# A change to a kernel

A Trainium2 kernel in raw Bass. Each change is traced through the code before it is run; then its result is given, and at the end why.

## The inputs

From the reference program:

~~~python
kernel_name = 'mk_xattn_ffn_d2_seqx_r8_9a4541'
~~~

The reference program's inputs, by name, type and shape:

~~~text
x: float32 [8, 128, 512]
ctx_4096: float32 [8, 128, 512]
mask_BxSxS2_bk0: bool [8, 128, 128]
mask_1x1xSxS2_bk0: bool [1, 1, 128, 128]
L0_xattn_position_bias: float32 [32, 128, 128]
L0_xattn_ln_weight: float32 [512]
L0_xattn_w_q: float32 [4096, 512]
L0_xattn_w_k: float32 [4096, 512]
L0_xattn_w_v: float32 [4096, 512]
L0_xattn_w_out: float32 [512, 4096]
L0_ffn_w_gate: float32 [1376, 512]
L0_ffn_b_gate: float32 [1376]
L0_ffn_w_up: float32 [1376, 512]
L0_ffn_b_up: float32 [1376]
L0_ffn_w_down: float32 [512, 1376]
L0_ffn_b_down: float32 [512]
L1_xattn_Wq: float32 [512, 4096]
L1_xattn_Wk: float32 [512, 1024]
L1_xattn_Wv: float32 [512, 1024]
L1_xattn_Wo: float32 [4096, 512]
L1_ffn_lora_A: float32 [8, 16, 512]
L1_ffn_lora_B: float32 [8, 512, 16]
L1_ffn_W: float32 [512, 512]
L1_ffn_bias: float32 [512]
L1_ffn_lora_weights: float32 [8]
~~~

## The kernel

This version passes the check below. Parts that the changes do not touch are left out, as marked.

~~~python
from contextlib import ExitStack
import numpy as np
import concourse.bass as bass
from concourse import mybir
F32 = mybir.dt.float32
F32R = mybir.dt.float32r
U8 = mybir.dt.uint8
ALU = mybir.AluOpType
ACT = mybir.ActivationFunctionType
AX_X = mybir.AxisListType.X
P = 128
B = 8
D = 512
DC = D // P
# ... lines 15 to 28 left out
LOGIT_CAP = 30.0
ATTN_MULT = 0.08838834764831845
# ... lines 31 to 40 left out
class Core:
    KINDS = ("A", "B", "V", "O")
    def __init__(self, nc, ctx):
        self.nc, self.ctx = nc, ctx
        self.banks = ctx.enter_context(nc.psum_tensor("banks", [P, 8, 512], F32))
        self.resid = self.sb(ctx, "resid", [P, B, D], F32)
# ... lines 47 to 50 left out
        self.wt = {k: self.pair(ctx, "wt" + k, [P, WEIGHTS]) for k in self.KINDS}
        self.stats = self.sb(ctx, "stats", [P, B, 6])
        self.moments = self.sb(ctx, "moments", [P, B, 2])
        self.var_eps = self.sb(ctx, "var_eps", [P, B])
        self.rstd = self.sb(ctx, "rstd", [P, B])
# ... lines 56 to 64 left out
class Early:
    def __init__(self, core, tag, names, loads):
        self.core, self.loads = core, loads
# ... lines 68 to 75 left out
    def split_hi(self, act, used=None):
        for kind, name, src, n in self.loads:
# ... lines 78 to 80 left out
            self.core.nc.scalar.copy(self.core.wt[kind][0][:, 0:n], self.core.raw[kind][:, 0:n])\
                .then_inc(self.w_hi[name], 1)
    def split_lo(self, pool, kinds=None):
        for kind, name, src, n in self.loads:
# ... lines 85 to 87 left out
            pool.tensor_tensor(self.core.wt[kind][1][:, 0:n], self.core.raw[kind][:, 0:n],
                               f32(self.core.wt[kind][0][:, 0:n]), ALU.subtract).then_inc(self.w_lo[name], 1)
class Norm:
    BANK = 4
    def __init__(self, core, tag, row, complete, banks_free=None):
        self.core, self.row_src, self.complete, self.banks_free = core, row, complete, banks_free
# ... lines 94 to 106 left out
    def statistics(self, dve, b):
        core = self.core
        dve.wait_ge(self.complete[0], self.complete[1] + b + 1)
        dve.bn_stats(core.stats[:, b, :], core.resid[:, b, :]).then_inc(self.stats_done, 1)
    def mean_and_variance(self, dve, b):
        dve.wait_ge(self.stats_done, b + 1)
        dve.bn_aggr(self.core.moments[:, b, :], self.core.stats[:, b, :]).then_inc(self.moments_done, 1)
    def reciprocal_std(self, pool, b):
        core = self.core
        one = slice(b, b + 1)
        pool.wait_ge(self.moments_done, b + 1)
        pool.tensor_scalar(core.var_eps[:, one], core.moments[:, b, 1:2], EPS, None, ALU.add).then_inc(self.var_ready, 1)
        pool.wait_ge(self.var_ready, b + 1)
        pool.tensor_tensor(core.rstd[:, one], core.var_eps[:, one], core.power[:, one], ALU.pow)\
            .then_inc(self.rstd_ready, 1)
    def add_rows(self, pool):
        core = self.core
        pool.wait_ge(self.row_in, DMA)
        for b in range(B):
            pool.tensor_tensor(core.resid[:, b, :], core.resid[:, b, :], core.row[:, :], ALU.add)\
                .then_inc(self.row_added, 1)
    def scale(self, dve, b):
        core = self.core
# ... lines 130 to 132 left out
        dve.tensor_scalar(core.normed[:, b % 2, :], core.resid[:, b, :], core.moments[:, b, 0:1],
                          core.rstd[:, b:b + 1], ALU.subtract, ALU.mult).then_inc(self.normed_ready, 1)
    def turn(self, pe, b):
        core = self.core
# ... lines 137 to 146 left out
    def high(self, act, b):
        act.wait_ge(self.turned, b + 1)
        self.core.nc.scalar.copy(self.core.xT[0][:, :, tok(b)], self.bank(b)).then_inc(self.hi_ready, 1)
    def low(self, dve, b):
        dve.wait_ge(self.hi_ready, b + 1)
        xT = self.core.xT
        dve.tensor_tensor(xT[1][:, :, tok(b)], self.bank(b), f32(xT[0][:, :, tok(b)]), ALU.subtract)\
# ... lines 154 to 161 left out
    def weave_vector(self, dve, step):
        for b in range(B + 4):
# ... lines 164 to 169 left out
            if 1 <= b <= B:
                self.scale(dve, b - 1)
            if b < B:
                self.mean_and_variance(dve, b)
    def weave_scalar(self, act):
        for b in range(B):
            self.high(act, b)
# ... lines 177 to 185 left out
def cross_attention_phase(core, io, norm_row, after):
    nc = core.nc
    resid, xT, cT, ident, banks = core.resid, core.xT, core.cT, core.ident, core.banks
    with ExitStack() as ctx:
        sb, pair, sem = core.sb, core.pair, core.sem
        raw, wt = core.raw, core.wt
# ... lines 192 to 206 left out
        scale = sb(ctx, "s_scale", [P, B])
        twice = sb(ctx, "s_twice", [P, B])
        mean_scaled = sb(ctx, "s_mean_scaled", [P, B])
# ... lines 210 to 234 left out
        twice_steps = sem("s_twice_steps")
        twice_ready = sem("s_twice_ready")
        bias_loaded = sem("x_bias_loaded")
        mask_in = sem("x_mask_in")
        hidden_added = sem("x_hidden_added")
        mask_ready = sem("x_mask_ready")
        some_ready = sem("x_some_ready")
        biased_ready = sem("x_biased_ready")
        proj_ready = sem("x_proj_ready")
        proj_free = sem("x_proj_free")
        scores_ready = sem("x_scores_ready")
        logits_ready = sem("x_logits_ready")
        top_ready = sem("x_top_ready")
        exp_done = sem("x_exp_done")
        raw_inv = sem("x_raw_inv")
        inv_ready = sem("x_inv_ready")
        probs_ready = sem("x_probs_ready")
        turned = sem("x_turned")
        pT_ready = sem("x_pT_ready")
        pv_ready = sem("x_pv_ready")
        att_hi = sem("x_att_hi")
        att_lo = sem("x_att_lo")
        PER = 20
# ... lines 258 to 263 stand in the diff
            if isinstance(g, int) and g == PAIRS:
                return PER * g - 8 + n
            return PER * g + (4 if is_last(g) else -4) + n
        def seq_v(g, n):
            return PER * g + (-4 if is_last(g) else 4) + n
        def seq_b(g, n):
            return PER * g + (0 if is_last(g) else 8) + n
        norm = Norm(core, "n1", norm_row, (proj_free, seq_out(PAIRS, 0)), (att_lo, 4 * PAIRS))
        def x_bank(b):
            return banks[:, 4 + b % 4, :].rearrange("p (c t) -> p c t", c=DC)
        def half_of(which):
            return slice(which * DC * P, (which + 1) * DC * P)
        def wqk(kind, hl, which, c):
            return wt[kind][hl][:, (which * DC + c) * P:(which * DC + c + 1) * P]
        def loop(engine, body):
            with engine.Fori(1, PAIRS - 1) as g:
                body(g, False, False)
            body(PAIRS - 1, False, True)
        with nc.Block() as block:
            @block.sync
            def _(sp):
                def load(kind, g, first=False):
                    if not first:
                        sp.wait_ge(w_hi[kind], g)
                        sp.wait_ge(w_lo[kind], g)
                    src = io["w" + kind]
                    sp.dma_start(raw[kind][:, :], src[bass.ds(g, 1), :, :].rearrange("o p n -> p (o n)"))\
                        .then_inc(raw_in[kind], DMA)
                def bias(g, first=False):
                    if not first:
                        sp.wait_ge(biased_ready, 2 * g)
                    sp.dma_start(bias_in[:, :, :],
                                 io["bias"][bass.ds(g, 1)].rearrange("o h q k -> q (o h) k")).then_inc(bias_loaded, DMA)
                def key_half(kind):
                    sp.dma_start(raw[kind][:, half_of(1)], io["w" + kind][0, :, half_of(1)]).then_inc(key_in[kind], DMA)
                def query_half(kind):
# ... lines 300 to 308 stand in the diff
                def x_load(n):
                    sp.dma_start(resid[:, 2 * n:2 * n + 2, :], x4[:, 2 * n:2 * n + 2, :]).then_inc(x_in[n], DMA)
                key_half("A")
                for c in range(DC):
                    sp.dma_start(ctx_raw[c], c4[:, c, :]).then_inc(ctx_in[c], DMA)
                key_half("B")
                x_load(0)
                sp.dma_start(ln_w[:, :], io["ln_w"].partition_broadcast(P)).then_inc(ln_in, DMA)
                sp.dma_start(ident[:, :], io["ident"]).then_inc(ident_in, DMA)
                x_load(1)
                load("V", 0, True)
                x_load(2)
                x_load(3)
                query_half("A")
                query_half("B")
                sp.dma_start(mask8[:, :, :], io["mask"].rearrange("b q k -> q b k")).then_inc(mask_in, DMA)
                bias(0, True)
                load("O", 0, True)
                sp.wait_ge(centred_ready, B)
                norm.load_row(sp)
                loop(sp, body)
                after.load(sp, {k: ((w_hi[k], PAIRS), (w_lo[k], PAIRS)) for k in core.KINDS})
            @block.tensor
            def _(pe):
# ... lines 333 to 335 left out
                def qk(kind, seq, n):
# ... lines 337 to 339 left out
                    for c in range(DC):
                        mm = product(pe, banks[:, n, :], (wqk(kind, 0, which, c), wqk(kind, 1, which, c)),
                                     [s[:, c, half * HALF:(half + 1) * HALF] for s in src], c == 0, c == DC - 1)
                    mm.then_inc(proj_ready, 1)
                def values(g):
                    pe.wait_ge(w_hi["V"], g + 1)
                    pe.wait_ge(w_lo["V"], g + 1)
                    for n in range(4):
                        values_of(n, seq_v(g, n))
                def values_of(n, seq):
                    bank_free(seq)
                    for t in range(2):
                        b = 2 * n + t
                        for c in range(DC):
                            mm = product(pe, banks[:, n, t * 256:(t + 1) * 256], [s[:, c, tok(b)] for s in cT],
                                         [w[:, c * 256:(c + 1) * 256] for w in wt["V"]], c == 0, c == DC - 1)
                    mm.then_inc(proj_ready, 1)
# ... lines 357 to 385 left out
                def output_batch(g, b):
                    if b % HB == 0:
                        pe.wait_ge(att_lo, 4 * g + b // HB - 1)
                    bank_free(seq_out(g, b))
                    for h in range(2):
                        mm = product(pe, banks[:, b % PROJ_BANKS, :], [s[:, h, tok(b)] for s in att],
                                     [w[:, h * D:(h + 1) * D] for w in wt["O"]], h == 0, h == 1)
                    mm.then_inc(proj_ready, 1)
                def key_chunk(kind, first_bank, c):
                    for half in range(2):
                        x = [s[:, c, half * HALF:(half + 1) * HALF] for s in cT]
                        mm = product(pe, banks[:, first_bank + half, :], (wqk(kind, 0, 1, c), wqk(kind, 1, 1, c)),
                                     x, c == 0, c == DC - 1)
                        if c == DC - 1:
                            mm.then_inc(proj_ready, 1)
                def query(kind, seq, half):
                    bank_free(seq)
                    for c in range(DC):
                        mm = product(pe, banks[:, seq % PROJ_BANKS, :], (wqk(kind, 0, 0, c), wqk(kind, 1, 0, c)),
                                     [s[:, c, half * HALF:(half + 1) * HALF] for s in xT], c == 0, c == DC - 1)
                    mm.then_inc(proj_ready, 1)
                def turn_x(b):
                    pe.wait_ge(x_scaled, b + 1)
                    if b >= 4:
                        pe.wait_ge(x_lo, b - 3)
# ... lines 411 to 418 stand in the diff
                        pe.wait_ge(ctx_lo, c + 1)
                        key_chunk("A", K_A0, c)
                    pe.wait_ge(key_hi["B"], 1)
                    pe.wait_ge(key_lo["B"], 1)
                    for c in range(DC):
                        key_chunk("B", K_B0, c)
                    pe.wait_ge(ident_in, DMA)
# ... lines 426 to 434 stand in the diff
                    pe.wait_ge(x_lo, 4)
                    query("A", Q_A0, 0)
                    pe.wait_ge(x_lo, B)
                    query("A", Q_A0 + 1, 1)
                    scores(0, 0, Q_A0, 0, True)
                    query("B", Q_B0, 0)
                    scores(0, 1, Q_A0 + 1, 0, True)
                    query("B", Q_B0 + 1, 1)
                    turn(0, 0, True)
                    scores(1, 0, Q_B0, 1)
                    turn(0, 1, True)
                    scores(1, 1, Q_B0 + 1, 1)
                    pv(0, 0, 0, 0)
                    pv(0, 1, 0, 0)
                def body(g, first, last):
                    a, bb = 2 * g, 2 * g + 1
                    pe.wait_ge(w_hi["A"], g + 1)
                    pe.wait_ge(w_lo["A"], g + 1)
                    qk("A", seq_a(g, 0), 0)
                    qk("A", seq_a(g, 1), 1)
                    qk("A", seq_a(g, 2), 2)
                    turn(a - 1, 0)
                    qk("A", seq_a(g, 3), 3)
# ... lines 458 to 462 left out
                    if not last:
# ... lines 464 to 473 left out
                    for half in range(2):
                        if not last:
                            pv(a, half, 0, g)
                        scores(bb, half, seq_b(g, 2 + half), 1)
                    if last:
# ... lines 479 to 492 left out
            def _(act):
                def exps(n, j):
                    act.wait_ge(top_ready, 2 * n + j + 1)
                    for i in range(HB):
                        b = HB * j + i
                        e = nc.scalar.activation(probs[:, b, :], probs[:, b, :], ACT.Exp, bias=top[:, b:b + 1],
# ... lines 499 to 509 left out
                def weights(kind, g, used=None):
                    act.wait_ge(raw_in[kind], DMA * (g + 1))
                    if used is not None:
                        act.wait_ge(proj_ready, used + 1)
                    nc.scalar.copy(wt[kind][0][:, :], raw[kind][:, :]).then_inc(w_hi[kind], 1)
                def key_half(kind):
                    act.wait_ge(key_in[kind], DMA)
                    nc.scalar.copy(wt[kind][0][:, half_of(1)], raw[kind][:, half_of(1)]).then_inc(key_hi[kind], 1)
                def query_half(kind):
                    act.wait_ge(raw_in[kind], DMA)
                    nc.scalar.copy(wt[kind][0][:, half_of(0)], raw[kind][:, half_of(0)]).then_inc(w_hi[kind], 1)
                def context(c):
                    act.wait_ge(ctx_in[c], DMA)
                    nc.scalar.copy(cT[0][:, c, :], ctx_raw[c]).then_inc(ctx_hi, 1)
                def keep(dst, seq):
                    act.wait_ge(proj_ready, seq + 1)
                    nc.scalar.copy(dst, banks[:, seq % PROJ_BANKS, :]).then_inc(proj_free, 1)
                def keep_values(n):
                    keep(v[:, 2 * n:2 * n + 2, :].rearrange("p b f -> p (b f)"), V0 + n)
                def scale_x(b):
                    act.wait_ge(scale_ready, b // 2 + 1)
                    act.wait_ge(centred_ready, b + 1)
                    nc.scalar.activation(centred[:, b % 4, :], centred[:, b % 4, :], ACT.Copy,
                                         scale=scale[:, b:b + 1]).then_inc(x_scaled, 1)
# ... lines 534 to 554 stand in the diff
                        if n == 1:
                            query_half("A")
# ... lines 557 to 564 stand in the diff
                    weights("O", 0)
                    probs_turned(0, 0, True)
                    probs_turned(0, 1, True)
                    attn_hi(0, 0, 0)
                    attn_hi(0, 1, 0)
                    weights("V", 1, V0 + 3)
                    weights("B", 1, Q_B0 + 1)
                def body(g, first, last):
                    a = 2 * g
                    exps(a - 1, 0)
                    exps(a - 1, 1)
                    probs_turned(a - 1, 0)
                    probs_turned(a - 1, 1)
                    attn_hi(a - 1, 0, 1)
                    attn_hi(a - 1, 1, 1)
                    exps(a, 0)
                    exps(a, 1)
                    if not last:
                        weights("A", g + 1, seq_a(g, 3))
                        weights("O", g, seq_out(g, 7))
                    probs_turned(a, 0)
                    probs_turned(a, 1)
                    if not last:
# ... lines 588 to 590 left out
                        weights("V", g + 1, seq_v(g, 3))
                        weights("B", g + 1, seq_b(g, 3))
# ... lines 593 to 597 left out
                used = {"A": (proj_ready, seq_a(PAIRS - 1, 3) + 1), "V": (proj_ready, seq_v(PAIRS - 1, 3) + 1)}
                after.split_hi(act, used)
                weights("O", PAIRS - 1, seq_out(PAIRS - 1, 7))
# ... lines 601 to 608 left out
            def _(dve):
# ... lines 610 to 620 left out
                def inverse(n, j):
                    dve.wait_ge(exp_done, 2 * n + j + 1)
                    part = slice(HB * j, HB * (j + 1))
                    dve.reciprocal(inv[:, part], total[:, part]).then_inc(raw_inv, 1)
                    dve.wait_ge(raw_inv, 2 * n + j + 1)
                    dve.tensor_tensor(inv[:, part], inv[:, part], some[:, part], ALU.mult).then_inc(inv_ready, 1)
                def low(dst, src, hi, done):
                    dve.tensor_tensor(dst, src, f32(hi), ALU.subtract).then_inc(done, 1)
                def keep(dst, bank, seq):
                    dve.wait_ge(proj_ready, seq + 1)
                    dve.tensor_copy(dst, banks[:, bank, :]).then_inc(proj_free, 1)
                def qk(seq, n, head, slot):
                    if n == 0:
                        dve.wait_ge(scores_ready, 2 * head)
                    cut = slice((n % 2) * HALF, (n % 2 + 1) * HALF)
                    keep(q[:, cut] if n < 2 else k_[:, slot, cut], n, seq)
                def query(seq, half, head):
                    if head:
                        dve.wait_ge(scores_ready, 2 * head + half - 1)
                    keep(q[:, half * HALF:(half + 1) * HALF], seq % PROJ_BANKS, seq)
                def attn_lo(n, j, slot):
                    dve.wait_ge(att_hi, 2 * n + j + 1)
                    cut = slice(j * HALF, (j + 1) * HALF)
                    low(att[1][:, slot, cut], banks[:, TURN_BANK + j, :], att[0][:, slot, cut], att_lo)
                def output(g):
                    for b in range(B):
                        output_batch(g, b)
                def output_batch(g, b):
# ... lines 649 to 658 stand in the diff
                        .then_inc(ctx_lo, 1)
                def statistics(n):
                    dve.wait_ge(x_in[n], DMA)
                    for b in (2 * n, 2 * n + 1):
                        dve.bn_stats(core.stats[:, b, :], resid[:, b, :]).then_inc(stats_done, 1)
                    for b in (2 * n, 2 * n + 1):
                        dve.wait_ge(stats_done, b + 1)
                        dve.bn_aggr(core.moments[:, b, :], core.stats[:, b, :]).then_inc(moments_done, 1)
                def centre(b):
                    dve.wait_ge(moments_done, b + 1)
                    if b >= 4:
                        dve.wait_ge(x_turned, b - 3)
                    dve.scalar_tensor_tensor(centred[:, b % 4, :], resid[:, b, :], core.moments[:, b, 0:1], ln_w[:, :],
                                             ALU.subtract, ALU.mult).then_inc(centred_ready, 1)
                def x_low(b):
                    dve.wait_ge(x_hi, b + 1)
                    low(xT[1][:, :, tok(b)], x_bank(b), xT[0][:, :, tok(b)], x_lo)
                def start():
                    context(0)
                    context(1)
                    context(2)
                    context(3)
                    statistics(0)
                    dve.wait_ge(ln_in, DMA)
                    centre(0)
                    centre(1)
                    for n in range(1, 4):
                        statistics(n)
                        if n > 1:
                            x_low(2 * n - 4)
                        centre(2 * n)
                        if n > 1:
                            x_low(2 * n - 3)
                        centre(2 * n + 1)
                    for b in range(4, B):
                        x_low(b)
                    dve.wait_ge(mask_in, DMA)
                    dve.tensor_reduce(some[:, :], mask8[:, :, :], AX_X, ALU.max).then_inc(some_ready, 1)
                    dve.wait_ge(some_ready, 1)
                    dve.wait_ge(proj_free, Q_A0)
# ... lines 699 to 715 stand in the diff
                    a = 2 * g
                    logits(a - 1, 0)
                    logits(a - 1, 1)
                    inverse(a - 1, 0)
                    qk(seq_a(g, 0), 0, a, 0)
                    inverse(a - 1, 1)
                    for n in range(1, 4):
                        qk(seq_a(g, n), n, a, 0)
                    logits(a, 0)
                    attn_lo(a - 1, 0, 1)
                    logits(a, 1)
                    attn_lo(a - 1, 1, 1)
                    inverse(a, 0)
                    inverse(a, 1)
                    if not last:
                        output(g)
                    for n in range(4):
                        if n == 0:
                            dve.wait_ge(pv_ready, 4 * g)
                        keep(v[:, 2 * n:2 * n + 2, :].rearrange("p b f -> p (b f)"), n, seq_v(g, n))
                    for n in range(4):
                        qk(seq_b(g, n), n, a + 1, 1)
                    if not last:
# ... lines 739 to 741 left out
                dve.wait_ge(hidden_added, B)
# ... lines 743 to 746 left out
                inverse(tail, 0)
                inverse(tail, 1)
# ... lines 749 to 755 left out
            def _(pool):
                def weights(kind, g):
                    pool.wait_ge(w_hi[kind], g + 1)
                    pool.tensor_tensor(wt[kind][1][:, :], raw[kind][:, :], f32(wt[kind][0][:, :]), ALU.subtract)\
                        .then_inc(w_lo[kind], 1)
                def bias(n, slot, first=False):
                    pool.wait_ge(bias_loaded, 8 * (n - slot) + DMA)
                    if not first:
                        pool.wait_ge(top_ready, 2 * n)
                    row = bias_in[:, slot, :].unsqueeze(1).to_broadcast([P, B, P])
                    pool.tensor_tensor(biased[:, :, :], mask[:, :, :], row, ALU.add).then_inc(biased_ready, 1)
                def normalise(n, j):
                    pool.wait_ge(inv_ready, 2 * n + j + 1)
                    part = slice(HB * j, HB * (j + 1))
                    rows = inv[:, part].unsqueeze(2).to_broadcast([P, HB, P])
                    pool.tensor_tensor(probs[:, part, :], probs[:, part, :], rows, ALU.mult).then_inc(probs_ready, 1)
                def key_half(kind):
                    pool.wait_ge(key_hi[kind], 1)
                    pool.tensor_tensor(wt[kind][1][:, half_of(1)], raw[kind][:, half_of(1)], f32(wt[kind][0][:, half_of(1)]),
                                       ALU.subtract).then_inc(key_lo[kind], 1)
                def query_half(kind):
                    pool.wait_ge(w_hi[kind], 1)
                    pool.tensor_tensor(wt[kind][1][:, half_of(0)], raw[kind][:, half_of(0)], f32(wt[kind][0][:, half_of(0)]),
                                       ALU.subtract).then_inc(w_lo[kind], 1)
                def scale_of(n):
                    two = slice(2 * n, 2 * n + 2)
                    pool.wait_ge(moments_done, 2 * n + 2)
                    pool.tensor_scalar(core.var_eps[:, two], core.moments[:, two, 1], 1.0 + EPS, EPS * EPS, ALU.mult, ALU.add)\
                        .then_inc(scale_steps, 1)
                    pool.wait_ge(scale_steps, n + 1)
                    pool.tensor_tensor(scale[:, two], core.var_eps[:, two], core.power[:, two], ALU.pow)\
                        .then_inc(scale_ready, 1)
                def twice_of():
                    pool.wait_ge(scale_ready, 4)
                    pool.tensor_scalar(core.var_eps[:, :], core.moments[:, :, 1], EPS, None, ALU.add).then_inc(twice_steps, 1)
# ... lines 791 to 797 stand in the diff
                    pool.memset(core.power[:, :], -0.5).then_inc(power_set, 1)
                    key_half("A")
                    key_half("B")
                    pool.wait_ge(power_set, 1)
                    scale_of(0)
                    weights("V", 0)
                    scale_of(1)
                    scale_of(2)
# ... lines 806 to 839 stand in the diff
                normalise(HEADS - 1, 1)
                after.split_lo(pool)
                weights("O", PAIRS - 1)
                norm.weave_gpsimd(pool)
    return norm
def ffn_phase(core, io, before, weights_early, norm_row, after):
    nc = core.nc
    resid, xT, banks = core.resid, core.xT, core.banks
    with ExitStack() as ctx:
        sb, pair, sem = core.sb, core.pair, core.sem
        gu_raw = [core.raw["A"], core.raw["B"]]
        gu = [core.wt["A"], core.wt["B"]]
        d_raw = [core.raw["V"], core.raw["O"]]
        dn = [core.wt["V"], core.wt["O"]]
        gate = sb(ctx, "f_gate", [P, 2, TOK])
        hidden = sb(ctx, "f_hidden", [P, 2, TOK])
        hid = pair(ctx, "f_hid", [P, 2, TOK])
        bias = sb(ctx, "f_bias", [P, 2, 2])
        bias_in = [sem(f"f_bias_in{par}") for par in range(2)]
        gu_in = [weights_early.raw_in["gu"], sem("f_gu_in1")]
        d_in = [weights_early.raw_in["down"], sem("f_d_in1")]
        gu_hi, gu_lo = weights_early.w_hi["gu"], weights_early.w_lo["gu"]
# ... lines 862 to 888 left out
        with nc.Block() as block:
            @block.sync
            def _(sp):
                def body(c, par, turn):
# ... lines 893 to 909 left out
                    sp.dma_start(bias[0:m, par, :], src).then_inc(bias_in[par], DMA)
                norm.load_row(sp)
                loop(sp, body)
                after.load(sp, {"B": ((gu_hi, FULL), (gu_lo, FULL)), "O": ((d_hi, FULL), (d_lo, FULL)),
                                "A": ((gu_hi, FULL + 1), (gu_lo, FULL + 1))})
            @block.tensor
            def _(pe):
# ... lines 917 to 950 left out
            def _(act):
                def weights(c, par, turn):
                    m = rows(c)
                    act.wait_ge(gu_in[par], DMA * (turn + 1))
                    if not isinstance(c, int) or c >= 2:
                        act.wait_ge(proj_ready, seq_gu(c - 2, 3) + 1)
                    nc.scalar.copy(gu[par][0][:, 0:2 * DC * m], gu_raw[par][:, 0:2 * DC * m]).then_inc(gu_hi, 1)
                    act.wait_ge(d_in[par], DMA * (turn + 1))
                    if not isinstance(c, int) or c >= 2:
                        act.wait_ge(proj_ready, seq_down(c - 2, 7) + 1)
                    nc.scalar.copy(dn[par][0][0:m, 0:D], d_raw[par][0:m, 0:D]).then_inc(d_hi, 1)
                def body(c, par, turn):
                    m = rows(c)
                    act.wait_ge(bias_in[par], DMA * (turn + 1))
                    for half in range(2):
# ... lines 966 to 969 left out
                        nc.scalar.activation(gate[0:m, par, cut], banks[0:m, half, :], ACT.Silu,
                                             bias=bias[0:m, par, 0:1])\
                            .then_inc(gate_ready, 1)
                    if not isinstance(c, int) or c < FULL:
                        weights(c + 1, 1 - par, turn + par)
# ... lines 975 to 981 left out
                used = {"B": (proj_ready, seq_gu(FULL - 1, 3) + 1), "O": (proj_ready, seq_down(FULL - 1, 7) + 1),
                        "A": (proj_ready, seq_gu(FULL, 3) + 1)}
# ... lines 984 to 986 left out
            def _(dve):
# ... lines 988 to 990 left out
                def down_batch(c, b):
                    dve.wait_ge(proj_ready, seq_down(c, b) + 1)
                    dve.tensor_tensor(resid[:, b, :], banks[:, down_bank(c, b), :], resid[:, b, :], ALU.add)\
                        .then_inc(down_free, 1)
                def body(c, par, turn):
                    m = rows(c)
                    dve.wait_ge(bias_in[par], DMA * (turn + 1))
                    for half in range(2):
# ... lines 999 to 1003 left out
                        dve.scalar_tensor_tensor(hidden[0:m, par, cut], banks[0:m, 2 + half, :], bias[0:m, par, 1:2],
                                                 gate[0:m, par, cut], ALU.add, ALU.mult).then_inc(hidden_ready, 1)
# ... lines 1006 to 1013 left out
            def _(pool):
                def weights(c, par):
                    m = rows(c)
                    n = 2 * DC * m
                    pool.wait_ge(gu_hi, c + 1)
                    pool.tensor_tensor(gu[par][1][:, 0:n], gu_raw[par][:, 0:n], f32(gu[par][0][:, 0:n]), ALU.subtract)\
                        .then_inc(gu_lo, 1)
                    pool.wait_ge(d_hi, c + 1)
                    pool.tensor_tensor(dn[par][1][0:m, 0:D], d_raw[par][0:m, 0:D], f32(dn[par][0][0:m, 0:D]), ALU.subtract)\
                        .then_inc(d_lo, 1)
                def body(c, par, turn):
                    m = rows(c)
                    if not isinstance(c, int) or c < FULL:
                        weights(c + 1, 1 - par)
                    for half in range(2):
                        cut = slice(half * HALF, (half + 1) * HALF)
                        pool.wait_ge(hid_hi, 2 * c + half + 1)
                        pool.tensor_tensor(hid[1][0:m, par, cut], hidden[0:m, par, cut], f32(hid[0][0:m, par, cut]),
                                           ALU.subtract).then_inc(hid_lo, 1)
# ... lines 1033 to 1036 left out
GROUPED_BUFFER = {"K": "B", "Q": "O", "V": "A", "O": "V"}
def grouped_attention_phase(core, io, weights_early, norm_row, lora):
    nc = core.nc
    resid, xT, cT, ident, banks = core.resid, core.xT, core.cT, core.ident, core.banks
    ROUNDS = PAIRS // 4
    with ExitStack() as ctx:
        sb, pair, sem = core.sb, core.pair, core.sem
        SIZE = {"Q": 2 * DC * P, "K": DC * P, "V": 2 * DC * P, "O": 2 * D}
        raw = {k: core.raw[GROUPED_BUFFER[k]][:, 0:n] for k, n in SIZE.items()}
        wt = {k: [w[:, 0:n] for w in core.wt[GROUPED_BUFFER[k]]] for k, n in SIZE.items()}
# ... lines 1047 to 1052 left out
        pT = [pair(ctx, "g_pT", [P, HALF]), [w[:, SIZE["K"]:] for w in core.wt[spare]]]
# ... lines 1054 to 1130 left out
        with nc.Block() as block:
            @block.sync
            def _(sp):
# ... lines 1134 to 1142 left out
                def body(r, u, first, last):
                    final_round = isinstance(r, int) and r == ROUNDS - 1
                    if not last:
# ... lines 1146 to 1148 left out
                    if u == 1 and not final_round:
                        load("V", r + 1)
# ... lines 1151 to 1154 left out
                lora.load(sp, {"V": ((w_hi["V"], ROUNDS), (w_lo["V"], ROUNDS)),
                               "Q": ((w_hi["Q"], PAIRS), (w_lo["Q"], PAIRS))}, (scores_ready, 4 * PAIRS))
            @block.tensor
            def _(pe):
# ... lines 1159 to 1164 left out
                def project(s, at, kind, slot, half):
                    src = cT if kind == "K" else xT
                    bank_free(s)
                    for c in range(DC):
                        col = (slot * DC + c) * P
                        mm = product(pe, banks[:, at % PROJ_BANKS, :], [w[:, col:col + P] for w in wt[kind]],
                                     [x[:, c, half * HALF:(half + 1) * HALF] for x in src], c == 0, c == DC - 1)
                    mm.then_inc(proj_ready, 1)
                def values(r):
                    weights_ready("V", r)
                    for n in range(4):
                        s = seq(r, 0, V_AT + n)
                        bank_free(s)
                        for t in range(2):
                            for c in range(DC):
                                mm = product(pe, banks[:, (V_AT + n) % PROJ_BANKS, t * 256:(t + 1) * 256],
                                             [x[:, c, tok(2 * n + t)] for x in cT],
                                             [w[:, c * 256:(c + 1) * 256] for w in wt["V"]], c == 0, c == DC - 1)
# ... lines 1183 to 1203 left out
                def output_batch(r, u, b):
# ... lines 1205 to 1207 left out
                    for h in range(2):
                        mm = product(pe, banks[:, out_bank(r, u, b), :], [x[:, h, tok(b)] for x in att],
                                     [w[:, h * D:(h + 1) * D] for w in wt["O"]], h == 0, h == 1)
                    mm.then_inc(proj_ready, 1)
                def body(r, u, first, last):
# ... lines 1213 to 1260 left out
            def _(act):
                def part(j):
                    return probs[:, quarter(j), :].rearrange("p t k -> p (t k)")
                def tanhs(p, j):
                    act.wait_ge(scores_ready, nth_quarter(p, j))
                    nc.scalar.activation(part(j), banks[:, QUARTER_BANK + j, :], ACT.Tanh,
                                         scale=ATTN_MULT / LOGIT_CAP).then_inc(tanh_done, 1)
# ... lines 1268 to 1290 left out
                def weights(kind, n, used=None):
                    act.wait_ge(raw_in[kind], DMA * (n + 1))
                    if used is not None:
                        act.wait_ge(proj_ready, used + 1)
                    nc.scalar.copy(wt[kind][0], raw[kind]).then_inc(w_hi[kind], 1)
                def body(r, u, first, last):
# ... lines 1297 to 1316 left out
                    if not last:
                        weights("Q", p + 1, seq(r, u, Q_AT[u] + 3))
                    if u == 0 or (u == 2 and not final_round):
                        weights("K", 2 * r + u // 2 + 1, seq(r, u, K_AT[u] + 1))
                    softmax(p)
                    if u == 1 and not final_round:
                        weights("V", r + 1, seq(r, 0, V_AT + 3))
                    if last:
                        lora.split_ab_hi(act)
                    weights("O", p, None if first else seq_out(r, u, 7))
# ... lines 1327 to 1353 left out
            def _(dve):
                def wide(table):
                    return table[:, :].unsqueeze(1).to_broadcast([P, HB, P])
                def logits(p, j):
                    dve.wait_ge(tanh_done, nth_quarter(p, j))
                    part = probs[:, quarter(j), :]
                    dve.scalar_tensor_tensor(part, part, cap[:, 0:1], wide(mask), ALU.mult, ALU.add)\
                        .then_inc(logits_ready, 1)
                def inverse(p, j):
                    dve.wait_ge(exp_done, nth_quarter(p, j))
                    dve.reciprocal(inv[:, quarter(j)], total[:, quarter(j)]).then_inc(inv_ready, 1)
                def rotate_cos(at, par, nth):
# ... lines 1366 to 1370 left out
                    dve.tensor_tensor(out, bank, wide(cos), ALU.mult).then_inc(proj_free, 1)
# ... lines 1372 to 1376 left out
                def low(out, src, hi, done):
                    dve.tensor_tensor(out, src, f32(hi), ALU.subtract).then_inc(done, 1)
# ... lines 1379 to 1384 left out
                def output(r, u, b):
                    dve.wait_ge(proj_ready, seq_out(r, u, b) + 1)
                    dve.tensor_tensor(resid[:, b, :], banks[:, out_bank(r, u, b), :], resid[:, b, :],
                                      ALU.add).then_inc(proj_free, 1)
                def body(r, u, first, last):
# ... lines 1390 to 1417 left out
                    for step, j, outs in ((logits, 0, 1), (logits, 1, 1), (logits, 2, 1), (inverse, 0, 0), (logits, 3, 1),
                                          (inverse, 1, 1), (inverse, 2, 1), (inverse, 3, 2)):
                        step(p, j)
                        for _ in range(outs):
                            if not first:
                                output(r, u, done)
                            if last and done == 5:
# ... lines 1425 to 1433 left out
                dve.tensor_scalar(mask_raw[:, :], mask8[:, :], MASKED, -MASKED, ALU.mult, ALU.add).then_inc(mask_steps, 1)
                dve.wait_ge(mask_steps, 2)
                dve.tensor_scalar(cap[:, :], some[:, :], LOGIT_CAP, None, ALU.mult).then_inc(cap_ready, 1)
                dve.tensor_scalar(mask[:, :], mask_raw[:, :], some[:, 0:1], None, ALU.mult).then_inc(mask_ready, 1)
# ... lines 1438 to 1455 left out
            def _(pool):
                def weights(kind, n):
                    pool.wait_ge(w_hi[kind], n + 1)
                    pool.tensor_tensor(wt[kind][1], raw[kind], f32(wt[kind][0]), ALU.subtract)\
                        .then_inc(w_lo[kind], 1)
                def normalise(p, j):
                    pool.wait_ge(inv_ready, nth_quarter(p, j))
                    rows = inv[:, quarter(j)].unsqueeze(2).to_broadcast([P, 4, P])
                    pool.tensor_tensor(probs[:, quarter(j), :], probs[:, quarter(j), :], rows, ALU.mult)\
                        .then_inc(probs_ready, 1)
                def rotate_sin(par, nth):
                    pool.wait_ge(swap_done, nth + 1)
                    part = swapped[:, par, :].rearrange("p (b t) -> p b t", b=HB)
                    pool.tensor_tensor(part, part, sin[:, :].unsqueeze(1).to_broadcast([P, HB, P]), ALU.mult)\
                        .then_inc(sin_done, 1)
                def body(r, u, first, last):
# ... lines 1472 to 1476 left out
                    if not last:
                        weights("Q", p + 1)
                    if u == 0 or (u == 2 and not final_round):
                        weights("K", 2 * r + u // 2 + 1)
                    for j in range(4):
                        normalise(p, j)
                    if u == 1 and not final_round:
                        weights("V", r + 1)
                    weights("O", p)
# ... lines 1486 to 1489 left out
class Lora:
    BUFFERS = ("V", "Q")
    def __init__(self, core, io):
        self.core, self.io = core, io
        buffers = [GROUPED_BUFFER[k] for k in self.BUFFERS]
        self.w_raw = [core.raw[buffers[c // 2]][:, c % 2 * D:(c % 2 + 1) * D] for c in range(DC)]
        self.w = [[w[:, c % 2 * D:(c % 2 + 1) * D] for w in core.wt[buffers[c // 2]]] for c in range(DC)]
# ... lines 1497 to 1529 left out
    def split_ab_lo(self, dve):
        dve.wait_ge(self.ab_in, 2 * DMA)
        dve.wait_ge(self.coef_in, LORA // RANK * DMA)
        dve.tensor_scalar(self.b_scaled, self.b_raw, self.coef[:, 0:1], LORA_SCALE, ALU.mult, ALU.mult)\
            .then_inc(self.b_ready, 1)
        for n, (src, dst) in enumerate(((self.a_raw, self.a2), (self.b_scaled, self.b2))):
            dve.wait_ge(self.ab_hi, n + 1)
            dve.tensor_tensor(dst[1][:, :], src, f32(dst[0][:, :]), ALU.subtract).then_inc(self.ab_lo, 1)
# ... lines 1538 to 1551 left out
    def split_w_lo(self, pool, c):
        pool.wait_ge(self.w_hi, c + 1)
        pool.tensor_tensor(self.w[c][1], self.w_raw[c], f32(self.w[c][0]), ALU.subtract).then_inc(self.w_lo, 1)
def last_phase(core, before, lora, out):
    resid, xT, banks = core.resid, core.xT, core.banks
# ... lines 1557 to 1559 left out
    with core.nc.Block() as block:
        @block.sync
        def _(sp):
            for b in range(B):
                sp.wait_ge(added, b + 1)
                sp.dma_start(out[b, :, :], resid[:, b, :]).then_inc(stored, DMA)
            sp.wait_ge(stored, B * DMA)
        @block.tensor
        def _(pe):
# ... lines 1569 to 1575 left out
        def _(pool):
            before.add_rows(pool)
        @block.vector
        def _(dve):
            for b in range(B):
                dve.wait_ge(out_ready, b + 1)
                dve.wait_ge(before.row_added, b + 1)
                dve.tensor_tensor(resid[:, b, :], banks[:, b % 4, :], resid[:, b, :], ALU.add).then_inc(added, 1)
def build(nc, io, out):
    def first_of(name):
        return io[name][0:1].rearrange("o p n -> p (o n)")
    with ExitStack() as ctx:
        core = Core(nc, ctx)
        ffn = Early(core, "f", ("gu", "down"), [("A", "gu", first_of("f_gu"), WEIGHTS), ("V", "down", first_of("f_d"), D)])
        grouped = Early(core, "g", tuple(GROUPED_BUFFER),
                        [(GROUPED_BUFFER[k], k, first_of("g_w" + k), n) for k, n in (("K", D), ("Q", 2 * D), ("V", 2 * D))])
# ... lines 1592 to 1663 left out
~~~

## The check

Each version is built for the chip and then run in the instruction-level simulator with its race detector on. The run must end, and the outputs must be finite and agree with the reference within bounds. A version can fail by a data race, a semaphore race, a deadlock, NaN or inf, wrong values, a read of memory that it has not written, or a refusal by the build. The simulator fills memory that was never written with NaN and refuses most reads of bytes that still belong to an earlier tile.

## Change 1, to the kernel above

~~~diff
--- before.py
+++ after.py
@@ -258,6 +258,7 @@
         def seq_a(g, n):
             return PER * g - 8 + n
         K_A0, K_B0, V0, Q_A0, Q_B0 = 0, 2, 4, 8, 10
+        WARM = 8
         def is_last(g):
             return isinstance(g, int) and g == PAIRS - 1
         def seq_out(g, n):
@@ -300,9 +301,9 @@
                     sp.dma_start(raw[kind][:, half_of(0)], io["w" + kind][0, :, half_of(0)]).then_inc(raw_in[kind], DMA)
                 def body(g, first, last):
                     load("A", g)
-                    bias(g)
                     load("V", g)
                     load("B", g)
+                    bias(g)
                     load("O", g)
                 x4 = io["x"].rearrange("b p d -> p b d")
                 c4 = io["ctxT"].rearrange("(c p) t -> p c t", p=P)
@@ -411,8 +412,12 @@
                     for c in range(DC):
                         mm = pe.transpose(banks[:, 4 + b % 4, tok(c)], centred[:, b % 4, tok(c)], ident[:, :])
                     mm.then_inc(x_turned, 1)
+                def warm(n):
+                    for _ in range(n):
+                        pe.matmul(banks[:, 4, :], wqk("A", 0, 1, 0), wt["A"][0][:, half_of(1)], start=True, stop=True)
                 def start():
                     pe.wait_ge(key_hi["A"], 1)
+                    warm(WARM)
                     pe.wait_ge(key_lo["A"], 1)
                     for c in range(DC):
                         pe.wait_ge(ctx_hi, c + 1)
@@ -426,9 +431,9 @@
                     pe.wait_ge(w_hi["V"], 1)
                     pe.wait_ge(w_lo["V"], 1)
                     for n in range(4):
-                        values_of(n, V0 + n)
                         turn_x(2 * n)
                         turn_x(2 * n + 1)
+                        values_of(n, V0 + n)
                     for kind in "AB":
                         pe.wait_ge(w_hi[kind], 1)
                         pe.wait_ge(w_lo[kind], 1)
@@ -534,21 +539,25 @@
                 def high(b):
                     act.wait_ge(x_turned, b + 1)
                     nc.scalar.copy(xT[0][:, :, tok(b)], x_bank(b)).then_inc(x_hi, 1)
+                def add_hidden(b):
+                    act.wait_ge(twice_ready, 1)
+                    nc.scalar.activation(resid[:, b, :], resid[:, b, :], ACT.Identity, bias=mean_scaled[:, b:b + 1],
+                                         scale=twice[:, b:b + 1]).then_inc(hidden_added, 1)
                 def start():
                     key_half("A")
-                    context(0)
-                    context(1)
+                    for c in range(DC):
+                        context(c)
                     key_half("B")
-                    context(2)
-                    context(3)
+                    weights("V", 0)
                     for half in range(2):
                         keep(k_[:, 0, half * HALF:(half + 1) * HALF], K_A0 + half)
-                    weights("V", 0)
                     scale_x(0)
                     scale_x(1)
                     for half in range(2):
                         keep(k_[:, 1, half * HALF:(half + 1) * HALF], K_B0 + half)
                     for n in range(4):
+                        high(2 * n)
+                        high(2 * n + 1)
                         if n < 3:
                             scale_x(2 * n + 2)
                             scale_x(2 * n + 3)
@@ -557,8 +566,8 @@
                         if n == 2:
                             query_half("B")
                         keep_values(n)
-                        high(2 * n)
-                        high(2 * n + 1)
+                    for b in range(B):
+                        add_hidden(b)
                     exps(0, 0)
                     exps(0, 1)
                     weights("A", 1, Q_A0 + 1)
@@ -649,10 +658,6 @@
                     dve.wait_ge(proj_ready, seq_out(g, b) + 1)
                     dve.tensor_tensor(resid[:, b, :], banks[:, b % PROJ_BANKS, :], resid[:, b, :], ALU.add)\
                         .then_inc(proj_free, 1)
-                def add_hidden(b):
-                    dve.wait_ge(twice_ready, 1)
-                    dve.tensor_scalar(resid[:, b, :], resid[:, b, :], twice[:, b:b + 1], mean_scaled[:, b:b + 1],
-                                      ALU.mult, ALU.subtract).then_inc(hidden_added, 1)
                 def context(c):
                     dve.wait_ge(ctx_hi, c + 1)
                     dve.tensor_tensor(cT[1][:, c, :], ctx_raw[c], f32(cT[0][:, c, :]), ALU.subtract)\
@@ -699,17 +704,11 @@
                     query(Q_A0, 0, 0)
                     query(Q_A0 + 1, 1, 0)
                     logits(0, 0)
-                    for b in range(2):
-                        add_hidden(b)
+                    inverse(0, 0)
                     logits(0, 1)
                     query(Q_B0, 0, 1)
-                    inverse(0, 0)
-                    for b in range(2, 4):
-                        add_hidden(b)
                     inverse(0, 1)
                     query(Q_B0 + 1, 1, 1)
-                    for b in range(4, B):
-                        add_hidden(b)
                     attn_lo(0, 0, 0)
                     attn_lo(0, 1, 0)
                 def body(g, first, last):
@@ -791,7 +790,8 @@
                     pool.wait_ge(twice_steps, 1)
                     pool.tensor_tensor(core.rstd[:, :], core.var_eps[:, :], core.power[:, :], ALU.pow).then_inc(twice_steps, 1)
                     pool.wait_ge(twice_steps, 2)
-                    pool.tensor_tensor(mean_scaled[:, :], core.moments[:, :, 0], core.rstd[:, :], ALU.mult).then_inc(twice_steps, 1)
+                    pool.scalar_tensor_tensor(mean_scaled[:, :], core.moments[:, :, 0], -1.0, core.rstd[:, :],
+                                              ALU.mult, ALU.mult).then_inc(twice_steps, 1)
                     pool.wait_ge(twice_steps, 3)
                     pool.tensor_scalar(twice[:, :], core.rstd[:, :], 1.0, None, ALU.add).then_inc(twice_ready, 1)
                 def start():
@@ -806,34 +806,31 @@
                     query_half("A")
                     scale_of(3)
                     query_half("B")
+                    twice_of()
                     pool.wait_ge(mask_in, DMA)
                     pool.tensor_scalar(mask[:, :, :], mask8[:, :, :], MASKED, -MASKED, ALU.mult, ALU.add)\
                         .then_inc(mask_ready, 1)
                     pool.wait_ge(mask_ready, 1)
                     pool.wait_ge(ctx_lo, DC)
                     bias(0, 0, True)
-                    twice_of()
                     normalise(0, 0)
                     normalise(0, 1)
                     weights("A", 1)
                     bias(1, 1)
                     weights("O", 0)
-                    weights("V", 1)
-                    weights("B", 1)
                 def body(g, first, last):
                     a = 2 * g
                     normalise(a - 1, 0)
                     normalise(a - 1, 1)
                     bias(a, 0)
+                    weights("V", g)
+                    weights("B", g)
                     normalise(a, 0)
                     normalise(a, 1)
                     if not last:
                         weights("A", g + 1)
                         weights("O", g)
                     bias(a + 1, 1)
-                    if not last:
-                        weights("V", g + 1)
-                        weights("B", g + 1)
                 start()
                 loop(pool, body)
                 normalise(HEADS - 1, 0)
~~~

### Trace

1. The hunks, in order.
- `WARM = 8`: a new constant.
- SP `body`: `bias(g)` moves behind `load("V", g)` and `load("B", g)` (`biased_ready`, `bias_loaded`, `raw_in`).
- PE `start`: `warm(WARM)` puts eight matmuls into PSUM bank 4, reading `wt["A"][0]`.
- PE `start`: `turn_x(2n)`, `turn_x(2n+1)` now precede `values_of(n)`.
- ACT: new `add_hidden` on `resid`; `start` reordered (contexts, `weights("V", 0)`, `high`, `add_hidden`).
- DVE: `add_hidden` removed, and `inverse(0, 0)` moved up.
- Pool `twice_of`: `mean_scaled` now comes from `scalar_tensor_tensor` with factor -1.0.
- Pool: `twice_of` earlier; `weights("V", ·)` and `weights("B", ·)` shifted from one body's end into the next body.

2. Warm matmuls. Do they read unwritten bytes? `wqk("A", 0, 1, 0)` is columns 512:640 and `half_of(1)` is 512:1024 of the high table. `nc.scalar.copy(wt[kind][0][:, half_of(1)], ...)` writes exactly those and increments `key_hi`, which PE waits for before `warm`. The low half is not read. The output is 512 fp32 columns, one bank, from a 128-column stationary operand; that is legal.

3. Does bank 4 collide? The K products use banks 0–3 (seq 0–3), and V uses seq 4–7 modulo 4, banks 0–3 again. Bank 4's next printed use is `turn_x(0)`, also on PE, and the Trainium skill's TensorE page says matmuls start and complete in program order. ACT and DVE read bank 4 only after `x_turned`. Each warm matmul has `start=True`, and the transposes overwrite. The later ACT rewrite of `wt["A"][0]` waits for `Q_A0 + 2` in `proj_ready`, an increment on a later matmul. Nothing remains from the warm values.

4. PE/ACT/DVE cycle in `start`, first trip. PE passes the K products and waits for `w_hi["V"]`, `w_lo["V"]`. ACT reaches `weights("V", 0)` after four contexts and two key halves, needing DMAs only. `turn_x(0)` needs `x_scaled` 1: ACT does `scale_x(0)` after keeping K_A, which PE has produced. ACT keeps K_B, then `high(0)`, `high(1)`, which need `x_turned` 1 and 2. PE provides these before `values_of(0)`. Then come `scale_x(2)`, `scale_x(3)` (pool `scale_of(1)`, DVE `centre(2)`, `centre(3)`, neither behind V), then `keep_values(0)`.

5. Trip n = 2. `turn_x(4)` wants `x_scaled` 5 and `x_lo` 1. ACT issued `scale_x(4)` in its n = 1 trip, needing `centred_ready` 5. DVE `centre(4)` follows `x_low(0)` (`x_hi` 1) and `x_turned` 1, both already met. `scale_of(2)` precedes pool `query_half("A")`, so `scale_ready` 3 does not depend on the ACT copy behind it. Trip n = 3: `scale_x(6)` wants `scale_ready` 4; pool `scale_of(3)` follows `query_half("A")`, whose `w_hi["A"]` ACT gave in n = 1. `turn_x(7)` wants `x_lo` 4, from `x_low(3)` after `high(3)`. No cycle. Bank 4 + b%4 is reused at b = 4 only after `x_lo` 1, hence after both readers.

6. `add_hidden` on ACT: are reads of `resid` overtaken? ACT has already waited in `scale_x(7)` for `centred_ready` 8, so every `centre` has read `resid`; the statistics came before through `moments_done`. The loads into `resid` are ordered by `x_in` through DVE. `bias` and `scale` are [P, 1] SBUF columns, a form the ScalarE page allows. `twice_ready` follows `twice_steps` 3, so `mean_scaled` and `twice` have both landed.

7. Arithmetic: before, `resid*twice - mean*rstd`. Now `mean_scaled = (mean * -1.0) * rstd`, and Identity gives `twice*resid + mean_scaled`. Same value.

8. Is the later DVE read of `resid` in `output_batch` ordered after ACT's write? Formerly both were on DVE; now a cross-engine wait is needed. `dve.wait_ge(hidden_added, B)` remains, and eight ACT increments meet it. It stands at function level after `body`; the calls of `start` and `loop` are in the left-out lines around it, so its place before the loop is not printed. In the passing code a wait on DVE's own increments serves its own read-after-write before `output`, which fits a place before the loop. Independently, `output_batch` needs `proj_ready` from PE `output_batch`, which needs `att_lo`, from `att_hi`, from ACT copies queued behind `add_hidden`. That chain rests on ACT's queue order and on the increment of a later ACT copy; the explicit wait covers the writes directly.

9. Can that wait hang? ACT performs `add_hidden` after `keep_values(3)`; `twice_ready` needs `scale_ready` 4 and pool's `query_half("B")`, whose ACT copy is in trip n = 2. Met. DVE `inverse(0, 0)` waits for `exp_done` 1: `exps(0, 0)` needs `top_ready` 1 from `logits(0, 0)`, queued before it, and no pool or PE action behind DVE. `logits(0, 1)` needs the scores of head 0 half 1, whose query copy `query(Q_A0 + 1, 1, 0)` precedes on DVE.

10. `twice_of` earlier: it overwrites `core.var_eps` after `scale_ready` 4, so the `pow` reads are over. The step counts 1, 2, 3 are unchanged. It touches no `ctx_raw`, so the `ctx_lo` wait behind it is not needed for it.

11. `pool.scalar_tensor_tensor`: all operands are SBUF, the argument order matches the DVE uses, and `moments[:, :, 0]` is a stepped [P, 8] read. GpSimd's ban is on PSUM only. The Trainium skill does not say whether Pool takes this instruction; that leaves a refusal possible.

12. Weight counts. `start` gives V 0 and B 0 (query half); body g gives V g and B g for g = 1 to PAIRS-1, in total PAIRS, as `after.load` requires. PE `values(g)` waits for `w_lo["V"]` g+1, delivered in pool body g after `bias(2g, 0)`. That needs `top_ready` 4g (logits of head 2g-1) and `bias_loaded` 16g + 16. No product of V or B at g stands in front of these: `inverse(a-1, 1)` follows only the A product `seq_a(g, 0)`.

13. SP, g = 1: V and B loads need counts of 1, from `start`; `bias(1)` needs `biased_ready` 2, also from `start`. g = 2: `load("V", 2)` needs `w_lo["V"]` 2, from pool body 1 behind `bias(2, 0)`, whose DMA SP issued in body 1. `bias(2)` needs 4, at the end of pool body 1. `load("B", 2)` is alike. The last body asks for counts from body PAIRS-2. ACT `weights("B", 1)` in `start` is met by SP body 1 with no pool body needed. No cycle closes.

14. Overwrite of `wt["V"][1]` by pool body g: it waits for `w_hi["V"]` g+1, which ACT gives after `proj_ready` for `seq_v(g-1, 3)`, so PE's reads are over. B is guarded alike.

15. Weighing: counts, banks and values all close. The riskiest new access is ACT's write of `resid` against DVE's `output_batch`, closed by `dve.wait_ge(hidden_added, B)` if it stands before the loop. Next is the Pool three-operand instruction. The forecast is a pass.

Verdict before the run: it passes the check (chance of passing: 80 in 100).

### Result

The version was refused by the build.

~~~text
ValueError: I-2163: Engine Pool is invalid for TensorScalarPtr instruction. Must be DVE. A scalar_tensor_tensor runs only on the Vector engine (DVE), and the compiler refuses the program. Use nc.vector.scalar_tensor_tensor
  line 754, in cross_attention_phase: @block.gpsimd
  line 834, in _: start()
  line 809, in start: twice_of()
  line 793, in twice_of: pool.scalar_tensor_tensor(mean_scaled[:, :], core.moments[:, :, 0], -1.0, core.rstd[:, :],
~~~

## Trying a fix

Step 11 left this refusal open. The message names `pool.scalar_tensor_tensor` at line 793, in `twice_of`, as a TensorScalarPtr that must be on DVE. Pool must form the negated product from its `tensor_scalar` and `tensor_tensor`, with one more `twice_steps` count. No other printed Pool line issues that instruction.

~~~diff
--- before.py
+++ after.py
@@ -791,7 +791,8 @@
                     pool.tensor_tensor(core.rstd[:, :], core.var_eps[:, :], core.power[:, :], ALU.pow).then_inc(twice_steps, 1)
                     pool.wait_ge(twice_steps, 2)
-                    pool.scalar_tensor_tensor(mean_scaled[:, :], core.moments[:, :, 0], -1.0, core.rstd[:, :],
-                                              ALU.mult, ALU.mult).then_inc(twice_steps, 1)
+                    pool.tensor_scalar(mean_scaled[:, :], core.moments[:, :, 0], -1.0, None, ALU.mult).then_inc(twice_steps, 1)
                     pool.wait_ge(twice_steps, 3)
+                    pool.tensor_tensor(mean_scaled[:, :], mean_scaled[:, :], core.rstd[:, :], ALU.mult).then_inc(twice_steps, 1)
+                    pool.wait_ge(twice_steps, 4)
                     pool.tensor_scalar(twice[:, :], core.rstd[:, :], 1.0, None, ALU.add).then_inc(twice_ready, 1)
                 def start():
~~~

Both replacement forms already run on Pool elsewhere in the kernel. The wait for 3 orders the in-place product after the negation, and the wait for 4 puts `twice_ready` behind it, so ACT reads finished values. Negation is exact. The added count has no other printed waiter. The remaining risk is a second fault hidden by the refusal, mainly the place of DVE's wait on `hidden_added`, which seems to stand before the loop. Chance of passing: 85 in 100.

The patched version passed the check.

The build accepts the patched version and the check passes, which confirms the two-instruction form; it was not run on a chip. The run did not test any other hunk alone, and the place of `dve.wait_ge(hidden_added, B)` before the loop stays a guess at left-out lines. The patch cures the fault for the check. It gives up the fused instruction, for one more Pool step and wait. DVE could issue the fused form instead, with a wait for `twice_steps` 2.

## Why change 1 failed

The rule comes from the build's message: the fused three-operand form belongs to the Vector engine alone, whatever its operands, shapes or semaphore order. Before the change, `twice_of` made `mean_scaled` with a `tensor_tensor`, which Pool accepts, and the subtraction in DVE's `add_hidden` supplied the sign.

On a chip. The build refuses this version, so no program exists and nothing reaches a chip.

The trace in hindsight. Step 11 went wrong in its weighing. It tested operand memory and argument order and left the engine question as a possible refusal; step 15 ranked that second and forecast a pass. Its sentence that GpSimd's ban is on PSUM only is false: the build also bars this instruction kind from Pool. The PSUM rule was no evidence that Pool has the instruction.

The printed code gave a hint, not proof: every other printed `scalar_tensor_tensor` is issued by `dve`, and Pool's printed arithmetic uses `tensor_tensor` and `tensor_scalar`. With the engine rule known, the added line alone decides the case.

Step 4's "neither behind V" is inexact: on Pool, `scale_of(1)` is queued behind `weights("V", 0)`, but that split needs only `w_hi["V"]`, which ACT gives without waiting for it, so no cycle follows. The patched version keeps the changes of steps 3 to 10 and passed.

To carry over. When a change introduces an instruction kind on an engine that did not issue it before, check that the engine accepts that kind, separately from memory and operands. `scalar_tensor_tensor` is refused on Pool, so the fused operation can be split there into `tensor_scalar` and `tensor_tensor`, with a wait where the second reads what the first wrote, or be issued on DVE with the waits that its operands and readers need.
